# A change to a kernel

A Trainium2 kernel in raw Bass. Each change is traced through the code before it is run; then its result is given, and at the end why.

## The inputs

From the reference program:

~~~python
kernel_name = 'mk_prb_d1_jaxref_r2_07ff84'
_drawn_inputs = setup_inputs
def setup_inputs(seed: int=0):
    np.random.seed(seed)
    _w = jnp.asarray
    def _L0_attn_setup():
        import jax, jax.numpy as jnp
        import numpy as np
        N_HEAD = 16
        Q_DIM = 64
        V_DIM = 64
        WINDOW = 129
        DIL = 1
        key = jax.random.key(seed)
        ks = jax.random.split(key, 9)
        B, N, E = (1, 1024, 512)
        s = 0.02
        return {'x': jax.random.normal(ks[0], (B, N, E), jnp.float32), 'Wq': jax.random.normal(ks[1], (E, N_HEAD * Q_DIM), jnp.float32) * s, 'bq': jax.random.normal(ks[2], (N_HEAD * Q_DIM,), jnp.float32) * s, 'Wk': jax.random.normal(ks[3], (E, N_HEAD * Q_DIM), jnp.float32) * s, 'bk': jax.random.normal(ks[4], (N_HEAD * Q_DIM,), jnp.float32) * s, 'Wv': jax.random.normal(ks[5], (E, N_HEAD * V_DIM), jnp.float32) * s, 'bv': jax.random.normal(ks[6], (N_HEAD * V_DIM,), jnp.float32) * s, 'Wo': jax.random.normal(ks[7], (N_HEAD * V_DIM, E), jnp.float32) * s, 'bo': jax.random.normal(ks[8], (E,), jnp.float32) * s}
    _L0_attn_in = _L0_attn_setup()
    def _L0_ffn_setup():
        import jax, jax.numpy as jnp
        import numpy as np
        D_MODEL = 512
        M = 64
        INNER = 16
        key = jax.random.key(seed)
        ks = jax.random.split(key, 9)
        def init(k, shape, fan_in):
            bound = 1.0 / np.sqrt(fan_in)
            return jax.random.uniform(k, shape, jnp.float32, -bound, bound)
        x = jax.random.normal(ks[0], (16, 2048, D_MODEL), dtype=jnp.float32)
        Win = init(ks[1], (D_MODEL, M), D_MODEL)
        bin_ = init(ks[2], (M,), D_MODEL)
        W1 = init(ks[3], (M, INNER), 1)
        b1 = init(ks[4], (M, INNER), 1)
        W2 = init(ks[5], (M, INNER), INNER)
        b2 = init(ks[6], (M,), INNER)
        Wout = init(ks[7], (M, D_MODEL), M)
        bout = init(ks[8], (D_MODEL,), M)
        return {'x': x, 'Win': Win, 'bin_': bin_, 'W1': W1, 'b1': b1, 'W2': W2, 'b2': b2, 'Wout': Wout, 'bout': bout}
    _L0_ffn_in = _L0_ffn_setup()
    _d = {'L0_attn_x': _L0_attn_in['x'], 'L0_attn_Wq': _L0_attn_in['Wq'], 'L0_attn_bq': _L0_attn_in['bq'], 'L0_attn_Wk': _L0_attn_in['Wk'], 'L0_attn_bk': _L0_attn_in['bk'], 'L0_attn_Wv': _L0_attn_in['Wv'], 'L0_attn_bv': _L0_attn_in['bv'], 'L0_attn_Wo': _L0_attn_in['Wo'], 'L0_attn_bo': _L0_attn_in['bo'], 'L0_ffn_Win': _L0_ffn_in['Win'], 'L0_ffn_bin_': _L0_ffn_in['bin_'], 'L0_ffn_W1': _L0_ffn_in['W1'], 'L0_ffn_b1': _L0_ffn_in['b1'], 'L0_ffn_W2': _L0_ffn_in['W2'], 'L0_ffn_b2': _L0_ffn_in['b2'], 'L0_ffn_Wout': _L0_ffn_in['Wout'], 'L0_ffn_bout': _L0_ffn_in['bout']}
    _x0 = _d['L0_attn_x']
    _d['L0_attn_x'] = jax.random.normal(jax.random.fold_in(jax.random.key(seed), 1), (8, 1024, 512), dtype=_x0.dtype)
    del _x0
    return _d
def setup_inputs(seed=0):
    import zlib
    import numpy as np
    out = dict(_drawn_inputs(seed))
    spreads = {}
    factors = {'L0_attn_bq': 25.596,
     'L0_attn_bk': 41.617,
     'L0_attn_bv': 4.228,
     'L0_attn_bo': 3.025,
     'L0_ffn_bin_': 8.0}
    for name, (base, spread) in spreads.items():
        noise = np.random.default_rng([zlib.crc32(name.encode()), seed]).standard_normal(out[name].shape)
        drawn = base * np.exp(spread * noise) if base else spread * noise
        out[name] = jnp.asarray(drawn.astype(out[name].dtype))
    for name, factor in factors.items():
        out[name] = (out[name] * factor).astype(out[name].dtype)
    return out
~~~

## The kernel

This version passes the check below. Parts that the changes do not touch are left out, as marked.

~~~python
from contextlib import ExitStack
import concourse.bass as bass
from concourse import mybir
F32 = mybir.dt.float32
F32R = mybir.dt.float32r
F16 = mybir.dt.float16
AXIS_X = mybir.AxisListType.X
ALU = mybir.AluOpType
ACT = mybir.ActivationFunctionType
P = 128
def band_attention_ffn(nc, x, Wq, bq, Wk, bk, Wv, bv, Wo, bo, Win, bin_, W1, b1, W2, b2, Wout, bout, out):
    B, N, E = x.shape
    HD = Wq.shape[1]
    D = 64
    PAIRS = HD // P
    M, INNER = W1.shape
    T = N // P
    KC = E // P
# ... lines 19 to 25 left out
    assert (E, N, HD, M, B) == (4 * P, 8 * P, 1024, 64, 8) and HALF + P <= WIN
    with ExitStack() as ctx:
        def sb(name, shape, dt=F32):
            return ctx.enter_context(nc.sbuf_tensor(name, shape, dt))
        def bank(name):
            return ctx.enter_context(nc.psum_tensor(name, [P, 512], F32))
        def sem(name):
            return ctx.enter_context(nc.semaphore(name))
        acc = sb("acc", [P, 2, T, E])
        xn = sb("xn", [P, T, E])
        ffn = xn[:].rearrange("p t e -> p (t e)")
        ffn_s, ffn_g = ffn[:, 0:LINE], ffn[:, LINE:2 * LINE]
        ffn_h = [ffn[:, 2 * LINE:3 * LINE], ffn[:, 3 * LINE:4 * LINE]]
# ... lines 39 to 48 stand in the diff
        wo_kept = nc.dram_tensor("wo_kept", [PAIRS, P, 2, E], F16, kind="Internal").ap()
        qT = [sb(f"qT_{part}", [P, N], F32R) for part in ("hi", "lo")]
        kT = [sb(f"kT_{part}", [P, N + 2 * HALF], F32R) for part in ("hi", "lo")]
        vT = sb("vT", [P, N])
        v = sb("v", [P, T, 2, 2, D], F16)
        probs = sb("probs", [P, 2, T, WIN])
        pT = [[sb(f"pT{i}_{part}", [P, 2 * LINE], F16) for part in ("hi", "lo")] for i in range(2)]
        o_part = [sb(f"o_part{i}", [P, LINE]) for i in range(2)]
        o_sum = [sb(f"o_sum{i}", [P, LINE]) for i in range(2)]
        oT = [sb(f"oT_{part}", [P, N], F16) for part in ("hi", "lo")]
        mask = sb("mask", [P, WIN])
        ident = sb("ident", [P, P])
        bias_row = sb("bias_row", [P, E])
        bias_2 = sb("bias_2", [P, E])
# ... lines 63 to 65 left out
        top, top_used, top_inv, top_dif = sb("top", [P, 5]), sb("top_used", [P, 5]), sb("top_inv", [P, 5]), sb("top_dif", [P, 5])
        w_scale, win_scale, win_unit = sb("w_scale", [P, PAIRS + 2, 4]), sb("win_scale", [P, 1]), sb("win_unit", [P, 2])
# ... lines 68 to 70 left out
        ones = sb("ones", [P, P])
        squares = sb("squares", [P, 5, E], F16)
        win_raw = sb("win_raw", [P, KC, M])
        win = sb("win", [P, KC, 2, M], F16)
        wout_raw = sb("wout_raw", [P, E])
        wout = [sb(f"wout_{part}", [P, E], F32R) for part in ("hi", "lo")]
# ... lines 77 to 87 left out
        ps = [bank(f"ps{i}") for i in range(8)]
        SCORE_BANK = ((2, 4), (3, 1), (7, 2), (0, 4))
        V_BANK, VT_BANK = (5, 2), (4, 6)
        QK_BANK = (6, 5, 7, 7)
        OUT_BANK = (5, 1, 1, 3, 7, 1, 6, 0)
        PT_BANK = ((1, 6), (0, 4), (0, 2), (6, 3))
        PV_BANK = (5, 1, 2, 3)
        XT_BANK = (7, 2, 2, 4, 7, 5, 3, 2)
        FIRST_XT_BANK = (7, 2, 0, 4)
# ... lines 97 to 110 stand in the diff
        ident_set, mask_set, bias_sum = sem("ident_set"), sem("mask_set"), sem("bias_sum")
        ln_stats, ln_agg, ln_eps = sem("ln_stats"), sem("ln_agg"), sem("ln_eps")
        ln_rstd, ln_shift = sem("ln_rstd"), sem("ln_shift")
        xn_ready, xn_first = sem("xn_ready"), sem("xn_first")
        xT_done, xT_hi, xT_lo = sem("xT_done"), sem("xT_hi"), sem("xT_lo")
        w_hi, w_lo = sem("w_hi"), sem("w_lo")
        wo_hi, wo_lo = sem("wo_hi"), sem("wo_lo")
        v_proj, v_in, v_stat, v_centered = sem("v_proj"), sem("v_in"), sem("v_stat"), sem("v_centered")
        v_back_ready = sem("v_back_ready")
        v_T, v_hi, v_lo = sem("v_T"), sem("v_hi"), sem("v_lo")
        qk_proj, qk_hi, qk_lo = sem("qk_proj"), sem("qk_hi"), sem("qk_lo")
        scored, masked, max_ready = sem("scored"), sem("masked"), sem("max_ready")
        exp_done, l_ready, inv_ready, norm_ready = sem("exp_done"), sem("l_ready"), sem("inv_ready"), sem("norm_ready")
        l_scaled = sem("l_scaled")
        w_top = [sem(f"w_top_{s}") for s in ("v", "q", "k", "o", "win")]
        top_sum, top_ready, root_ready, top_split = sem("top_sum"), sem("top_ready"), sem("root_ready"), sem("top_split")
        win_top_sum, win_top_ready, win_root_ready = sem("win_top_sum"), sem("win_top_ready"), sem("win_root_ready")
        win_top_split, w_scaled, win_scaled = sem("win_top_split"), sem("w_scaled"), sem("win_scaled")
        ones_set, bias_squares = sem("ones_set"), sem("bias_squares")
        bias_ready, unit_s_ready, unit_o_ready = sem("bias_ready"), sem("unit_s_ready"), sem("unit_o_ready")
        win_unit_ready, w_raised, wo_raised = sem("win_unit_ready"), sem("w_raised"), sem("wo_raised")
        normed, p_T, pT_hi, pT_lo = sem("normed"), sem("p_T"), sem("pT_hi"), sem("pT_lo")
        pv_done, o_half, o_summed, oT_hi, oT_lo = (sem(s) for s in ("pv_done", "o_half", "o_summed", "oT_hi", "oT_lo"))
        out_done, out_added = sem("out_done"), sem("out_added")
        bias_added = sem("bias_added")
        ffn_in, ffn_half, ffn_s_in = sem("ffn_in"), sem("ffn_half"), sem("ffn_s_in")
        ffn_relu, ffn_acc, ffn_g_hi, ffn_g_lo = sem("ffn_relu"), sem("ffn_acc"), sem("ffn_g_hi"), sem("ffn_g_lo")
        ffn_out, ffn_added = sem("ffn_out"), sem("ffn_added")
        hi, lo = 0, 1
        PASSES = [(hi, hi), (hi, lo), (lo, hi)]
        V_, Q_, K_ = 0, 1, 2
        x_d = x.rearrange("b (t p) e -> b p t e", p=P)
        out_d = out.rearrange("b (t p) e -> b p t e", p=P)
        w_d = [m.rearrange("(k p) (h c) -> h p k c", p=P, c=P) for m in (Wv, Wq, Wk)]
        wo_d = Wo.rearrange("(h p) e -> h p e", p=P)
# ... lines 146 to 157 stand in the diff
            return 4 * tp + 2 * h + i
        def tiles_of(half):
            return range(4 * half, 4 * half + 4)
        def xT_bank(b, i):
            return FIRST_XT_BANK[i] if b == 0 and i < KC else XT_BANK[i]
        def wait_for_rows(engine, b, half):
# ... lines 164 to 168 left out
        def run_steps(engine, step):
            for k in range(PAIRS):
                step(k, 0, k, attend=k >= 1, out_proj=k >= 2, split=True, split_next=k < PAIRS - 1)
            for b in range(1, B - 1):
                for k in range(PAIRS):
                    step(b * PAIRS + k, b, k)
            for k in range(PAIRS):
                step((B - 1) * PAIRS + k, B - 1, k, last=True)
            step(B * PAIRS, B, 0, proj=False, last=True)
            step(B * PAIRS + 1, B, 1, proj=False, attend=False, last=True)
        block = ctx.enter_context(nc.Block())
# ... lines 180 to 186 stand in the diff
            def load_kept(n, i, pair):
# ... lines 188 to 197 stand in the diff
            def load_output_kept(n, pair):
                sp.wait_ge(out_done, T * (n - 1))
                sp.wait_ge(wo_got, 16 * (n - 1))
                sp.dma_start(wo_split[:], wo_kept[pair]).then_inc(wo_got, 16)
            def store(b, half):
                tiles = slice(4 * half, 4 * half + 4)
                sp.wait_ge(out_added, b * PAIRS * T + (PAIRS - 1) * T + 4 * half + 4)
                sp.dma_start(out_d[b][:, tiles], acc[:, b % 2, tiles]).then_inc(stored[half], 16)
            def load_x(b, half):
                if b - 1 > 0:
                    sp.wait_ge(stored[half], 16 * (b - 1))
                tiles = slice(4 * half, 4 * half + 4)
                sp.dma_start(acc[:, b % 2, tiles], x_d[b][:, tiles]).then_inc(x_in[half], 16)
            def load_network(u):
                rows = slice(u * M, u * M + M)
                sp.dma_start(ffn_bin[rows], bin_.rearrange("(m o) -> m o", o=1)).then_inc(const_in, 16)
                for dst, src in ((w1c, W1), (b1c, b1), (w2c, W2)):
                    sp.dma_start(dst[rows], src).then_inc(const_in, 16)
                sp.dma_start(b2c[rows], b2.rearrange("(m o) -> m o", o=1)).then_inc(const_in, 16)
                sp.dma_start(wout_raw[rows], Wout).then_inc(const_in, 16)
# ... lines 218 to 231 stand in the diff
                writes = k == 1 and out_proj
                if split:
                    if k in (2, 3):
# ... lines 235 to 249 stand in the diff
                if k == 3 and not last:
                    load_x(b + 1, 1)
                if loads_next:
                    load_kept(n, V_, next_pair)
                if k == 1 and proj:
# ... lines 255 to 257 left out
                if loads_next:
                    load_kept(n, Q_, next_pair)
                    load_kept(n, K_, next_pair)
# ... lines 261 to 264 left out
            run_steps(sp, step)
            for t in range(T):
                sp.wait_ge(out_added, (B - 1) * PAIRS * T + (PAIRS - 1) * T + t + 1)
                sp.dma_start(out_d[B - 1][:, t], acc[:, (B - 1) % 2, t]).then_inc(stored[t // 4], 16)
            for half in range(2):
                sp.wait_ge(stored[half], 16 * (B + 3))
            for half in range(2):
                sp.wait_ge(x_in[half], 16 * (B - 1))
        @block.gpsimd
        def _(pool):
            pool.memset(ident[:], 0.0).then_inc(pool_set, 1)
            pool.memset(minus_half[:], -0.5).then_inc(pool_set, 1)
            pool.memset(ones[:], 1.0).then_inc(ones_set, 1)
            pool.wait_ge(pool_set, 1)
            pool.affine_select(out=ident[:], in_=ident[:], compare_op=ALU.not_equal, fill=1.0, base=0,
                               pattern=[[-1, P]], channel_multiplier=1).then_inc(ident_set, 1)
            def inverse_deviation(tiles, done):
                pool.wait_ge(ln_eps, done)
# ... lines 283 to 304 stand in the diff
            pool.wait_ge(pool_set, 4)
            pool.affine_select(out=mask[:], in_=mask[:], compare_op=ALU.is_ge, fill=0.0, base=2 * HALF,
                               pattern=[[-1, WIN]], channel_multiplier=1).then_inc(mask_set, 1)
            pool.wait_ge(const_in, 16 * N_CONST)
            pool.tensor_tensor(bias_row[:], bias_row[:], bias_2[:], ALU.add).then_inc(bias_sum, 1)
            pool.wait_ge(bias_sum, 1)
            def step(n, b, k, proj=True, attend=True, split=False, split_next=False, last=False, **_):
                j = n - 1
                def normalise_weights(half):
                    pool.wait_ge(norm_ready, 2 * j + half + 1)
                    for h in range(2):
                        for t in tiles_of(half):
                            c = column(t // 2, h, t % 2)
                            pool.tensor_scalar(probs[:, h, t], probs[:, h, t], inv_l[:, c:c + 1], neg_e[:, c:c + 1],
                                               ALU.mult, ALU.add).then_inc(normed, 1)
                def output_low(half):
                    cols = slice(half * LINE, half * LINE + LINE)
                    pool.wait_ge(oT_hi, 2 * j + half + 1)
                    pool.tensor_tensor(oT[lo][:, cols], o_sum[half][:], oT[hi][:, cols], ALU.subtract) \
# ... lines 324 to 331 left out
                if 0 < n <= PAIRS:
                    inverse_root(tops_of_step(n), top_ready, scaled_in(n), root_ready)
# ... lines 334 to 337 left out
                if n == 0:
                    inverse_root(tops_of_step(0), top_ready, scaled_in(0), root_ready)
                if split_next:
                    split_low(n + 1, V_)
                    split_low(n + 1, Q_)
# ... lines 343 to 350 left out
                if k == 5 and not last:
                    inverse_deviation(slice(0, T), b + 3)
                if k == 1 and proj and b > 0:
                    add_biases(3)
                if attend:
# ... lines 356 to 387 stand in the diff
                    act.wait_ge(ffn_g_lo, b)
                act.activation(xn[:, t], acc[:, b % 2, t], ACT.Identity, bias=shift[:, t:t + 1],
                               scale=rstd[:, t:t + 1]).then_inc(xn_ready, 1)
            def x_high(b, i):
                half, c = i // KC, i % KC
                act.wait_ge(xT_done, T * b + i + 1)
                act.activation(xT[hi][:, c, half * LINE:half * LINE + LINE], ps[xT_bank(b, i)][:], ACT.Copy) \
                    .then_inc(xT_hi, 1)
            for i, m in enumerate((bv, bq, bk)):
                rows = slice(i * PAIRS, i * PAIRS + PAIRS)
                act.dma_start(bias_rows[rows], m.rearrange("(h p) -> h p", p=P)).then_inc(bias_rows_in, 16)
            act.wait_ge(bias_T, 1)
            act.activation(bias_qkv[:, V_].rearrange("p h o -> p (h o)"), ps[BIAS_BANK][:, 0:PAIRS],
                           ACT.Copy, scale=X_SCALE * V_SCALE).then_inc(bias_in, 1)
            act.activation(bias_qkv[:, Q_:].rearrange("p i h o -> p (i h o)"),
                           ps[BIAS_BANK][:, PAIRS:3 * PAIRS], ACT.Copy, scale=X_SCALE).then_inc(bias_in, 1)
            weights_top(0, V_)
            weights_top(0, Q_)
# ... lines 406 to 422 stand in the diff
                    act.wait_ge(max_ready, 4 * j + tp + 1)
                    for h in range(2):
                        for i in range(2):
                            c, t = column(tp, h, i), 2 * tp + i
                            act.activation(probs[:, h, t], probs[:, h, t], ACT.Exp, bias=neg_max[:, c:c + 1],
                                           accum_out=row_sum[:, c:c + 1])
                    cols = slice(4 * tp, 4 * tp + 4)
                    act.activation(e0[:, cols], neg_max[:, cols], ACT.Exp).then_inc(exp_done, 1)
                def gather(half):
                    rows, other = (slice(0, M), slice(M, P)) if half == 0 else (slice(M, P), slice(0, M))
# ... lines 433 to 437 left out
                    act.activation(ffn_part[rows], ps[FFN_IN_BANK[half]][other], ACT.Identity, bias=ffn_bin[rows],
                                   scale=win_unit[rows, 1:2]).then_inc(ffn_half, 1)
                def relu(q):
# ... lines 441 to 444 left out
                    act.activation(ffn_h[q % 2], ffn_s, ACT.Relu, bias=b1c[:, q:q + 1], scale=w1c[:, q:q + 1]) \
                        .then_inc(ffn_relu, 1)
                def network_high():
                    act.wait_ge(ffn_acc, INNER * b + INNER)
                    act.activation(ffn_g_parts[hi][:], ffn_g, ACT.Copy).then_inc(ffn_g_hi, 1)
                def value_lines(half):
                    act.wait_ge(v_proj, 2 * n + half + 1)
                    src = ps[V_BANK[half]]
                    if half == 0:
                        act.activation(vT[:, HALF:HALF + LINE], src[:], ACT.Identity, scale=V_SCALE,
                                       accum_out=v_sums[:, 0:1]).then_inc(v_in, 1)
                    else:
                        act.activation(vT[:, HALF + LINE:N], src[:, 0:LINE - HALF], ACT.Identity, scale=V_SCALE,
                                       accum_out=v_sums[:, 1:2])
                        act.activation(vT[:, 0:HALF], src[:, LINE - HALF:LINE], ACT.Identity, scale=V_SCALE,
                                       accum_out=v_sums[:, 2:3]).then_inc(v_in, 1)
                def qk_high(s):
# ... lines 462 to 467 left out
                    act.activation(dst[:, half * LINE:half * LINE + LINE], ps[QK_BANK[s]][:], ACT.Identity,
                                   bias=bias_scaled[:, Q_ + s % 2, k:k + 1]).then_inc(qk_hi, 1)
# ... lines 470 to 475 left out
                def output_half(u):
# ... lines 477 to 482 left out
                    act.activation(o_part[h][rows], ps[PV_BANK[u]][D - h * D:2 * D - h * D], ACT.Identity,
                                   bias=v_back[rows], scale=1.0 / P_SCALE).then_inc(o_half, 1)
# ... lines 485 to 490 left out
                def values_high(i):
                    act.wait_ge(v_T, 2 * n + i + 1)
                    act.activation(v[:, 4 * i:4 * i + 4, :, hi, :].rearrange("p c h d -> p (c h) d"),
                                   ps[VT_BANK[i]][:].rearrange("p (c d) -> p c d", d=D), ACT.Copy).then_inc(v_hi, 1)
# ... lines 495 to 625 left out
                    normalise(b + 1, 0)
                if attend:
                    output_high(1)
                if attend and n <= PAIRS:
                    act.wait_ge(w_scaled, output_scales_of(j))
                    if T * j > 0:
# ... lines 632 to 638 stand in the diff
                if split_next:
                    split_high(n + 1, K_)
            run_steps(act, step)
        @block.vector
        def _(dve):
            for part in (hi, lo):
                dve.memset(f32(kT[part][:, 0:HALF]), 0.0).then_inc(dve_set, 1)
                dve.memset(f32(kT[part][:, HALF + N:]), 0.0).then_inc(dve_set, 1)
            def statistics(b, t):
                if b > 0 and t % 4 == 0:
                    dve.wait_ge(x_in[t // 4], 16 * b)
                elif b == 0 and t % 2 == 0:
                    dve.wait_ge(x_quarter[t // 2], 16)
                dve.bn_stats(stats[:, t], acc[:, b % 2, t]).then_inc(ln_stats, 1)
            def mean_and_variance(tiles, seen, done):
                dve.wait_ge(ln_stats, seen)
                for t in tiles:
                    last = dve.bn_aggr(mean_var[:, t], stats[:, t])
                last.then_inc(ln_agg, 1)
                cols = slice(tiles[0], tiles[-1] + 1)
                dve.wait_ge(ln_agg, done)
                dve.tensor_scalar(var_eps[:, cols], mean_var[:, cols, 1], EPS, X_SCALE ** -2, ALU.add, ALU.mult) \
                    .then_inc(ln_eps, 1)
            def shift_rows(cols, done):
                dve.wait_ge(ln_rstd, done)
                dve.scalar_tensor_tensor(shift[:, cols], mean_var[:, cols, 0], -1.0, rstd[:, cols],
                                         ALU.mult, ALU.mult).then_inc(ln_shift, 1)
# ... lines 666 to 669 left out
            def x_low(b, i):
# ... lines 671 to 673 left out
                dve.tensor_tensor(xT[lo][:, c, cols], ps[xT_bank(b, i)][:], xT[hi][:, c, cols], ALU.subtract) \
                    .then_inc(xT_lo, 1)
            def read_tops(cols, bank, done, count, ready):
                dve.wait_ge(done, count)
                dve.tensor_scalar(top_used[:, cols], ps[bank][:, TOP_COLUMN + cols.start:TOP_COLUMN + cols.stop],
                                  W_TOP ** -2, (W_FLOOR / W_TOP) ** 2, ALU.mult, ALU.max).then_inc(ready, 1)
            def power_of_two(cols, scale, split, ready, count):
                dve.scalar_tensor_tensor(top_dif[:, cols], top_inv[:, cols], ONE_BIT, top_inv[:, cols],
                                         ALU.mult, ALU.subtract).then_inc(split, 1)
                dve.wait_ge(split, count)
                dve.scalar_tensor_tensor(scale, top_inv[:, cols], ONE_BIT, top_dif[:, cols],
                                         ALU.mult, ALU.subtract).then_inc(ready, 1)
            def step_scales(n):
                cols = tops_of_step(n)
                dve.wait_ge(root_ready, scaled_in(n))
                power_of_two(cols, w_scale[:, n + 1, cols], top_split, w_scaled, scaled_in(n))
                if n < PAIRS - 1:
                    biases_and_unit(n + 1)
                if n > 0:
                    output_unit(n - 1)
            def output_unit(pair):
                dve.wait_ge(w_scaled, output_scales_of(pair))
                dve.scalar_tensor_tensor(unit_part[:, 1:2], w_scale[:, pair, V_:V_ + 1], X_SCALE * V_SCALE,
                                         w_scale[:, pair + 2, 3:4], ALU.mult, ALU.mult).then_inc(unit_o_ready, 1)
# ... lines 698 to 737 stand in the diff
            dve.tensor_scalar(win[:, :, hi], win_raw[:], win_scale[:], None, ALU.mult).then_inc(dve_set, 1)
            dve.tensor_scalar(win_unit[:, 0:1], win_scale[:], X_SCALE, None, ALU.mult).then_inc(win_unit_ready, 1)
            dve.wait_ge(dve_set, 5)
            dve.scalar_tensor_tensor(win[:, :, lo], win_raw[:], win_scale[:], win[:, :, hi],
                                     ALU.mult, ALU.subtract).then_inc(win_ready, 1)
            dve.wait_ge(win_unit_ready, 1)
            dve.reciprocal(win_unit[:, 1:2], win_unit[:, 0:1]).then_inc(win_unit_ready, 1)
            def split_network_out():
                dve.wait_ge(const_in, 16 * N_CONST)
                dve.tensor_copy(wout[hi][:], wout_raw[:]).then_inc(dve_set, 1)
                dve.wait_ge(dve_set, 6)
                dve.tensor_tensor(wout[lo][:], wout_raw[:], f32(wout[hi][:]), ALU.subtract).then_inc(wout_ready, 1)
            def step(n, b, k, proj=True, attend=True, out_proj=True, split_next=False, last=False, **_):
                j, o = n - 1, n - 2
                parity = (b + 1) % 2 if k < 2 else b % 2
                def mask_scores(tp):
# ... lines 754 to 758 left out
                    for h in range(2):
                        for i in range(2):
                            c, t = column(tp, h, i), 2 * tp + i
                            dve.tensor_tensor_reduce(out=probs[:, h, t],
# ... lines 763 to 765 left out
                                                     accum_out=row_max[:, c:c + 1]).then_inc(masked, 1)
                    dve.wait_ge(masked, 16 * j + 4 * tp + 4)
                    cols = slice(4 * tp, 4 * tp + 4)
                    dve.tensor_scalar(neg_max[:, cols], row_max[:, cols], -1.0, None, ALU.mult).then_inc(max_ready, 1)
                def denominators(half):
                    cols = slice(T * half, T * half + T)
                    dve.wait_ge(exp_done, 4 * j + 2 * half + 2)
                    dve.scalar_tensor_tensor(row_l[:, cols], e0[:, cols], float(N - WIN), row_sum[:, cols],
                                             ALU.mult, ALU.add).then_inc(l_ready, 1)
                    dve.wait_ge(l_ready, 2 * j + half + 1)
                    dve.tensor_scalar(row_s[:, cols], row_l[:, cols], 1.0 / P_SCALE, None, ALU.mult).then_inc(l_scaled, 1)
# ... lines 777 to 779 left out
                    dve.scalar_tensor_tensor(neg_e[:, cols], e0[:, cols], -1.0, inv_l[:, cols],
                                             ALU.mult, ALU.mult).then_inc(norm_ready, 1)
                def add_output(t):
# ... lines 783 to 787 left out
                    dve.scalar_tensor_tensor(acc[:, parity, t], ps[OUT_BANK[t]][:],
                                             unit_o[:, o % PAIRS:o % PAIRS + 1], acc[:, parity, t],
                                             ALU.mult, ALU.add).then_inc(out_added, 1)
                def network_line(half):
                    rows = slice(half * M, half * M + M)
                    dve.wait_ge(ffn_half, 2 * b + half + 1)
                    dve.scalar_tensor_tensor(ffn_s[rows], ps[FFN_IN_BANK[half]][rows], win_unit[rows, 1:2],
                                             ffn_part[rows], ALU.mult, ALU.add).then_inc(ffn_s_in, 1)
                def hidden(q):
# ... lines 797 to 799 left out
                    if q == 0:
                        dve.tensor_scalar(ffn_g, ffn_h[0], w2c[:, 0:1], b2c[:], ALU.mult, ALU.add).then_inc(ffn_acc, 1)
# ... lines 802 to 816 left out
                def qk_low(s):
# ... lines 818 to 823 left out
                    dve.scalar_tensor_tensor(part[lo], ps[QK_BANK[s]][:], bias_scaled[:, Q_ + s % 2, k:k + 1],
                                             f32(part[hi]), ALU.add, ALU.subtract).then_inc(qk_lo, 1)
                def weights_low(u, c):
                    cols = slice(c * LINE, c * LINE + LINE)
                    dve.wait_ge(pT_hi, 8 * j + 2 * u + c + 1)
                    dve.tensor_tensor(pT[u % 2][lo][:, cols], ps[PT_BANK[u][c]][:], pT[u % 2][hi][:, cols],
                                      ALU.subtract).then_inc(pT_lo, 1)
                def output_sum(u):
# ... lines 832 to 836 left out
                    dve.scalar_tensor_tensor(o_sum[half][rows], ps[PV_BANK[u]][rows], 1.0 / P_SCALE,
                                             o_part[h][rows], ALU.mult, ALU.add).then_inc(o_summed, 1)
                def centre_values():
# ... lines 840 to 844 left out
                    dve.tensor_scalar(v_new[:], v_mean[:, 1:2], 1.0 / N, None, ALU.mult).then_inc(v_stat, 1)
                    dve.wait_ge(v_stat, 3 * n + 3)
                    dve.tensor_scalar(vT[:], vT[:], v_new[:], None, ALU.subtract).then_inc(v_centered, 1)
                def values_low(i):
                    part = [v[:, 4 * i:4 * i + 4, :, p, :].rearrange("p c h d -> p (c h) d") for p in (hi, lo)]
                    dve.wait_ge(v_hi, 2 * n + i + 1)
                    dve.tensor_tensor(part[lo], ps[VT_BANK[i]][:].rearrange("p (c d) -> p c d", d=D), part[hi],
                                      ALU.subtract).then_inc(v_lo, 1)
# ... lines 853 to 1015 left out
        def _(pe):
# ... lines 1017 to 1019 left out
            def transpose_x(b, i):
                wait_for_rows(pe, b, i // KC)
                for t in tiles_of(i // KC):
                    last = transpose_tile(b, i, t)
                last.then_inc(xT_done, 1)
            def sum_tops(cols, bank, pair, done):
                out = ps[bank][:, TOP_COLUMN + cols.start:TOP_COLUMN + cols.stop]
                weights = cols.start < 3
                last = pe.matmul(out, ones[:], top[:, cols], start=True, stop=not weights, skip_group_check=True)
                if weights:
                    biases = slice(cols.start, min(cols.stop, 3))
                    last = pe.matmul(ps[bank][:, TOP_COLUMN + biases.start:TOP_COLUMN + biases.stop], ones[:],
                                     bias_squared[:, biases, pair], start=False, stop=True, skip_group_check=True)
                last.then_inc(done, 1)
            def sum_step_tops(n, bank):
                if n < PAIRS - 1:
                    for i in (V_, Q_, K_):
                        pe.wait_ge(w_top[i], n + 2)
                if n > 0:
                    pe.wait_ge(w_top[3], n)
                sum_tops(tops_of_step(n), bank, n + 1, top_sum)
            pe.wait_ge(ident_set, 1)
            for i in range(WARM_UP):
                pe.transpose(ps[V_BANK[0]][:, 0:P], ident[:], ident[:])
            pe.wait_ge(bias_rows_in, 16 * 3)
# ... lines 1045 to 1063 stand in the diff
                ln_next = proj and not last
                def scores(tp):
                    if tp == 0:
                        pe.wait_ge(qk_lo, 4 * j + 4)
                    for i in range(2):
                        t = 2 * tp + i
                        for a, (qp, kp) in enumerate(PASSES):
                            for h in range(2):
                                rows = slice(h * D, h * D + D)
                                last = pe.matmul(ps[SCORE_BANK[tp][h]][:, i * WIN:i * WIN + WIN],
# ... lines 1074 to 1076 left out
                def project(i, half, done, dst):
                    if split:
                        pe.wait_ge(w_lo, 3 * n + i + 1)
                    else:
                        pe.wait_ge(w_got[i], 16 * (n + 1))
                    for c in range(KC):
                        if n == 0 and i == V_ and half == 0:
                            pe.wait_ge(xT_lo, c + 1)
                        for a, (wp, xp) in enumerate(PASSES):
                            last = pe.matmul(dst[:], w[wp][:, i, c], xT[xp][:, c, half * LINE:half * LINE + LINE],
                                             start=(c == 0 and a == 0), stop=(c == KC - 1 and a == 2))
# ... lines 1088 to 1090 left out
                def project_out(t):
                    if t == 0 and o < PAIRS:
                        pe.wait_ge(wo_lo, o + 1)
# ... lines 1094 to 1154 left out
                if proj:
                    if k == 0 and b > 0:
                        pe.wait_ge(xT_lo, T * b + KC)
# ... lines 1158 to 1175 left out
                if attend:
# ... lines 1177 to 1182 left out
                    if n == 1:
                        pe.wait_ge(ffn_s_in, 2 * b + 2)
                        pe.wait_ge(top_ready, scaled_in(0))
# ... lines 1186 to 1191 left out
                if proj:
                    if n >= 1:
                        pe.wait_ge(v_lo, 2 * j + 2)
                    if n == 0:
                        pe.wait_ge(win_top_ready, 1)
# ... lines 1197 to 1254 left out
                if out_proj:
# ... lines 1256 to 1263 left out
                    if n <= PAIRS:
                        pe.wait_ge(top_ready, scaled_in(n))
# ... lines 1266 to 1332 left out
                if attend:
# ... lines 1334 to 1356 left out
                    if n == 1:
                        pe.wait_ge(top_ready, scaled_in(n))
# ... lines 1359 to 1411 left out
~~~

## The check

Each version is built for the chip and then run in the instruction-level simulator with its race detector on. The run must end, and the outputs must be finite and agree with the reference within bounds. A version can fail by a data race, a semaphore race, a deadlock, NaN or inf, wrong values, a read of memory that it has not written, or a refusal by the build. The simulator fills memory that was never written with NaN and refuses most reads of bytes that still belong to an earlier tile. The race detector takes semaphore waits and drains, with what follows from them, as order. Queue order serves between TensorE's matmuls and transposes, except in the row-tile case below; on another engine it does not order a compute instruction's write after an earlier compute instruction's read, whatever the distance. It also counts as data races, when nothing orders them, two engines on one PSUM bank and 32-partition quadrant, reads included; two matmuls from different row tiles of one tiling mode into one bank and quadrant; and two Pool instructions in which different Q7 cores both read or both write the same 16 partitions, the cores being counted from each operand's start partition. A wait on an engine's compute instruction covers its earlier compute instructions. Most reads of SBUF or PSUM bytes last written under another tensor's name are refused, padding included.

## Change 1, to the kernel above

~~~diff
--- before.py
+++ after.py
@@ -39,10 +39,10 @@
         ffn_part = ffn[:, 4 * LINE:5 * LINE]
         ffn_g_parts = [sb(f"ffn_g_{part}", [P, LINE], F32R) for part in ("hi", "lo")]
         xT = [sb(f"xT_{part}", [P, KC, N], F16) for part in ("hi", "lo")]
-        w_raw = sb("w_raw", [P, 3, KC, P])
+        w_raw = sb("w_raw", [P, 2, 3, KC, P])
         w_split = sb("w_split", [P, 3, 2, KC, P], F16)
         w = [w_split[:, :, part] for part in range(2)]
-        wo_raw = sb("wo_raw", [P, E])
+        wo_raw = sb("wo_raw", [P, 2, E])
         wo_split = sb("wo_split", [P, 2, E], F16)
         wo = [wo_split[:, part] for part in range(2)]
         w_kept = nc.dram_tensor("w_kept", [PAIRS, P, 3, 2, KC, P], F16, kind="Internal").ap()
@@ -97,14 +97,14 @@
         FFN_IN_BANK = (7, 3)
         FFN_OUT_BANK = ((0, 7), (1, 7), (2, 0), (7, 0))
         BIAS_BANK = 1
-        TOP_BANK, FIRST_TOP_BANK, TOP_COLUMN = 3, (1, 3, 6), 32
+        TOP_BANK, FIRST_TOP_BANK, TOP_COLUMN = 3, (1, 6), 32
         WARM_UP = 28
         bias_rows_in, win_in, const_in = sem("bias_rows_in"), sem("win_in"), sem("const_in")
         bias_T, bias_in = sem("bias_T"), sem("bias_in")
         x_quarter = [sem(f"x_quarter_{i}") for i in range(4)]
         x_in = [sem(f"x_in_{i}") for i in range(2)]
-        wo_in = sem("wo_in")
-        w_in = [sem(f"w_in_{s}") for s in "vqk"]
+        wo_in = [sem(f"wo_in_{s}") for s in range(2)]
+        w_in = [[sem(f"w_in_{s}{p}") for p in range(2)] for s in "vqk"]
         w_got, wo_got = [sem(f"w_got_{s}") for s in "vqk"], sem("wo_got")
         stored = [sem(f"stored_{i}") for i in range(2)]
         pool_set, dve_set, win_ready, wout_ready = sem("pool_set"), sem("dve_set"), sem("win_ready"), sem("wout_ready")
@@ -146,12 +146,12 @@
         N_CONST = 2 * 6 + 2
         def f32(a):
             return a.bitcast(F32)
-        def scales_of(pair, i):
-            return 1 if pair == 0 and i == V_ else 2 + pair
+        def scales_of(pair):
+            return pair + 1
         def output_scales_of(pair):
-            return 4 + pair
+            return pair + 3
         def scaled_in(step):
-            return step + 3
+            return step + 2
         def tops_of_step(n):
             return slice(0 if n < PAIRS - 1 else 3, 4 if 0 < n <= PAIRS else 3)
         def column(tp, h, i):
@@ -180,7 +180,7 @@
         @block.sync
         def _(sp):
             def load_raw(i, pair):
-                sp.dma_start(w_raw[:, i], w_d[i][pair]).then_inc(w_in[i], 16)
+                sp.dma_start(w_raw[:, pair % 2, i], w_d[i][pair]).then_inc(w_in[i][pair % 2], 16)
             def keep_weights(n, i, pair):
                 sp.wait_ge(w_lo, 3 * n + i + 1)
                 sp.dma_start(w_kept[pair][:, i], w_split[:, i]).then_inc(w_got[i], 16)
@@ -188,10 +188,10 @@
                 used, count = ((v_proj, 2 * n + 2), (qk_proj, 4 * n + 3), (qk_proj, 4 * n + 4))[i]
                 sp.wait_ge(used, count)
                 sp.dma_start(w_split[:, i], w_kept[pair][:, i]).then_inc(w_got[i], 16)
-            def load_output_raw(pair, splits):
-                if splits > 0:
-                    sp.wait_ge(wo_lo, splits)
-                sp.dma_start(wo_raw[:], wo_d[pair]).then_inc(wo_in, 16)
+            def load_output_raw(pair):
+                if pair > 1:
+                    sp.wait_ge(wo_lo, pair - 1)
+                sp.dma_start(wo_raw[:, pair % 2], wo_d[pair]).then_inc(wo_in[pair % 2], 16)
             def keep_output(n, pair):
                 sp.wait_ge(wo_lo, n)
                 sp.dma_start(wo_kept[pair], wo_split[:]).then_inc(wo_got, 16)
@@ -218,14 +218,16 @@
             for i in range(4):
                 sp.dma_start(acc[:, 0, 2 * i:2 * i + 2], x_d[0][:, 2 * i:2 * i + 2]).then_inc(x_quarter[i], 16)
                 if i == 1:
-                    load_raw(V_, 0)
-            load_raw(Q_, 0)
-            load_raw(K_, 0)
+                    for m in (V_, Q_, K_):
+                        load_raw(m, 0)
             sp.dma_start(win_raw[:], Win.rearrange("(k p) m -> p k m", p=P)).then_inc(win_in, 16)
             load_network(0)
             load_network(1)
             sp.dma_start(bias_row[:], bo.rearrange("(o e) -> o e", o=1).broadcast_to([P, E])).then_inc(const_in, 16)
             sp.dma_start(bias_2[:], bout.rearrange("(o e) -> o e", o=1).broadcast_to([P, E])).then_inc(const_in, 16)
+            for i in (V_, Q_, K_):
+                load_raw(i, 1)
+            load_output_raw(0)
             def step(n, b, k, proj=True, attend=True, out_proj=True, split=False, split_next=False, last=False):
                 next_pair = (k + 1) % PAIRS
                 loads_next = proj and not (last and k == PAIRS - 1)
@@ -235,15 +237,16 @@
                         load_x(b + 1, k - 2)
                     for i in (V_, Q_, K_):
                         keep_weights(n, i, k)
-                        if split_next:
-                            load_raw(i, k + 1)
+                        if k < PAIRS - 2:
+                            load_raw(i, k + 2)
                     if not split_next:
                         for i in (V_, Q_, K_):
                             sp.wait_ge(w_got[i], 16 * (n + 1))
                             load_kept(n, i, 0)
                     if attend:
                         keep_output(n, k - 1)
-                    load_output_raw(k, n)
+                    if split_next:
+                        load_output_raw(k + 1)
                     return
                 if k == 2:
                     store(b - 1, 1)
@@ -283,22 +286,21 @@
                 pool.tensor_tensor(rstd[:, tiles], var_eps[:, tiles], minus_half[:, tiles], ALU.pow).then_inc(ln_rstd, 1)
             def split_low(n, i):
                 pool.wait_ge(w_hi, 3 * n + i + 1)
-                pool.tensor_scalar(w_raw[:, i], w_raw[:, i], w_scale[:, n, i:i + 1], None, ALU.mult).then_inc(w_raised, 1)
+                pool.tensor_scalar(w_raw[:, n % 2, i], w_raw[:, n % 2, i], w_scale[:, n, i:i + 1], None, ALU.mult).then_inc(w_raised, 1)
                 pool.wait_ge(w_raised, 3 * n + i + 1)
-                pool.tensor_tensor(w[lo][:, i], w_raw[:, i], w[hi][:, i], ALU.subtract).then_inc(w_lo, 1)
+                pool.tensor_tensor(w[lo][:, i], w_raw[:, n % 2, i], w[hi][:, i], ALU.subtract).then_inc(w_lo, 1)
             def inverse_root(cols, ready, count, done):
                 pool.wait_ge(ready, count)
                 pool.tensor_tensor(top_inv[:, cols], top_used[:, cols], minus_half[:, cols], ALU.pow).then_inc(done, 1)
             pool.wait_ge(pool_set, 2)
             inverse_deviation(slice(0, 4), 1)
-            inverse_root(slice(0, 1), top_ready, 1, root_ready)
+            inverse_root(slice(0, 3), top_ready, 1, root_ready)
             split_low(0, V_)
-            inverse_root(slice(1, 3), top_ready, 2, root_ready)
+            split_low(0, Q_)
+            inverse_deviation(slice(4, T), 2)
+            split_low(0, K_)
+            inverse_root(slice(4, 5), win_top_ready, 1, win_root_ready)
             pool.memset(mask[:], 1.0).then_inc(pool_set, 1)
-            inverse_deviation(slice(4, T), 2)
-            inverse_root(slice(4, 5), win_top_ready, 1, win_root_ready)
-            split_low(0, Q_)
-            split_low(0, K_)
             pool.wait_ge(pool_set, 3)
             pool.affine_select(out=mask[:], in_=mask[:], compare_op=ALU.is_ge, fill=0.0, base=0,
                                pattern=[[1, WIN]], channel_multiplier=-1).then_inc(pool_set, 1)
@@ -356,32 +358,32 @@
                     output_low(1)
                 if attend and n <= PAIRS:
                     pool.wait_ge(wo_hi, j + 1)
-                    pool.tensor_scalar(wo_raw[:], wo_raw[:], w_scale[:, j + 2, 3:4], None, ALU.mult).then_inc(wo_raised, 1)
+                    pool.tensor_scalar(wo_raw[:, j % 2], wo_raw[:, j % 2], w_scale[:, j + 2, 3:4], None, ALU.mult).then_inc(wo_raised, 1)
                     pool.wait_ge(wo_raised, j + 1)
-                    pool.tensor_tensor(wo[lo][:], wo_raw[:], wo[hi][:], ALU.subtract).then_inc(wo_lo, 1)
+                    pool.tensor_tensor(wo[lo][:], wo_raw[:, j % 2], wo[hi][:], ALU.subtract).then_inc(wo_lo, 1)
                 if split_next:
                     split_low(n + 1, K_)
             run_steps(pool, step)
         @block.scalar
         def _(act):
             def weights_top(n, i):
-                act.wait_ge(w_in[i], 16 * (n + 1))
+                act.wait_ge(w_in[i][n % 2], 16 * (n // 2 + 1))
                 if n > 0:
-                    act.wait_ge(top_sum, scales_of(n - 1, K_))
-                act.activation(squares[:, i], w_raw[:, i].rearrange("p k c -> p (k c)"), ACT.Square,
+                    act.wait_ge(top_sum, scales_of(n - 1))
+                act.activation(squares[:, i], w_raw[:, n % 2, i].rearrange("p k c -> p (k c)"), ACT.Square,
                                accum_out=top[:, i:i + 1]).then_inc(w_top[i], 1)
             def output_top(pair):
-                act.wait_ge(wo_in, 16 * (pair + 1))
+                act.wait_ge(wo_in[pair % 2], 16 * (pair // 2 + 1))
                 if pair > 0:
                     act.wait_ge(top_sum, output_scales_of(pair - 1))
-                act.activation(squares[:, 3], wo_raw[:], ACT.Square, accum_out=top[:, 3:4]).then_inc(w_top[3], 1)
+                act.activation(squares[:, 3], wo_raw[:, pair % 2], ACT.Square, accum_out=top[:, 3:4]).then_inc(w_top[3], 1)
             def split_high(n, i):
-                act.wait_ge(w_scaled, scales_of(n, i))
+                act.wait_ge(w_scaled, scales_of(n))
                 if n > 0:
                     used, count = ((v_proj, 2 * n), (qk_proj, 4 * n - 1), (qk_proj, 4 * n))[i]
                     act.wait_ge(used, count)
                     act.wait_ge(w_got[i], 16 * n)
-                act.activation(w[hi][:, i], w_raw[:, i], ACT.Identity, scale=w_scale[:, n, i:i + 1]).then_inc(w_hi, 1)
+                act.activation(w[hi][:, i], w_raw[:, n % 2, i], ACT.Identity, scale=w_scale[:, n, i:i + 1]).then_inc(w_hi, 1)
             def normalise(b, t):
                 act.wait_ge(ln_shift, b + 2 if b > 0 else 1 + t // 4)
                 if b > 0:
@@ -406,17 +408,17 @@
             weights_top(0, K_)
             for t in (0, 1):
                 normalise(0, t)
+            split_high(0, V_)
             act.wait_ge(win_in, 16)
             act.activation(squares[:, 4, 0:KC * M], win_raw[:].rearrange("p k m -> p (k m)"), ACT.Square,
                            accum_out=top[:, 4:5]).then_inc(w_top[4], 1)
             x_high(0, 0)
-            split_high(0, V_)
+            split_high(0, Q_)
             for i in range(1, 4):
                 x_high(0, i)
-            split_high(0, Q_)
+            split_high(0, K_)
             for t in (4, 5):
                 normalise(0, t)
-            split_high(0, K_)
             def step(n, b, k, proj=True, attend=True, split=False, split_next=False, last=False, **_):
                 j = n - 1
                 def exps(tp):
@@ -632,7 +634,7 @@
                         act.wait_ge(out_done, T * j)
                     if j > 0:
                         act.wait_ge(wo_got, 16 * j)
-                    act.activation(wo[hi][:], wo_raw[:], ACT.Identity, scale=w_scale[:, j + 2, 3:4]).then_inc(wo_hi, 1)
+                    act.activation(wo[hi][:], wo_raw[:, j % 2], ACT.Identity, scale=w_scale[:, j + 2, 3:4]).then_inc(wo_hi, 1)
                 if n == 0:
                     split_high(n + 1, V_)
                     split_high(n + 1, Q_)
@@ -698,40 +700,37 @@
                 dve.wait_ge(unit_o_ready, 2 * pair + 1)
                 dve.reciprocal(unit_o[:, pair:pair + 1], unit_part[:, 1:2]).then_inc(unit_o_ready, 1)
             def biases_and_unit(pair):
-                dve.wait_ge(w_scaled, scales_of(pair, K_))
+                dve.wait_ge(w_scaled, scales_of(pair))
                 dve.tensor_tensor(bias_scaled[:, :, pair], bias_qkv[:, :, pair, 0], w_scale[:, pair, 0:3], ALU.mult) \
                     .then_inc(bias_ready, 1)
                 dve.scalar_tensor_tensor(unit_part[:, 0:1], w_scale[:, pair, Q_:Q_ + 1], X_SCALE ** 2,
                                          w_scale[:, pair, K_:K_ + 1], ALU.mult, ALU.mult).then_inc(unit_s_ready, 1)
                 dve.wait_ge(unit_s_ready, 2 * pair + 1)
                 dve.reciprocal(unit_s[:, pair:pair + 1], unit_part[:, 0:1]).then_inc(unit_s_ready, 1)
+            for t in tiles_of(0):
+                statistics(0, t)
+            mean_and_variance(tiles_of(0), 4, 1)
             dve.wait_ge(bias_in, 2)
             dve.scalar_tensor_tensor(bias_squared[:, V_], bias_qkv[:, V_, :, 0], (X_SCALE * V_SCALE * BIAS_TOP) ** -2,
                                      bias_qkv[:, V_, :, 0], ALU.mult, ALU.mult).then_inc(bias_squares, 1)
             dve.scalar_tensor_tensor(bias_squared[:, Q_:], bias_qkv[:, Q_:, :, 0], (X_SCALE * BIAS_TOP) ** -2,
                                      bias_qkv[:, Q_:, :, 0], ALU.mult, ALU.mult).then_inc(bias_squares, 1)
-            for t in tiles_of(0):
-                statistics(0, t)
-            mean_and_variance(tiles_of(0), 4, 1)
-            read_tops(slice(0, 1), FIRST_TOP_BANK[0], top_sum, 1, top_ready)
             shift_rows(slice(0, 4), 1)
-            dve.wait_ge(root_ready, 1)
-            power_of_two(slice(0, 1), w_scale[:, 0, 0:1], top_split, w_scaled, 1)
             first_rows(2)
             first_rows(3)
+            read_tops(slice(0, 3), FIRST_TOP_BANK[0], top_sum, 1, top_ready)
             statistics(0, 4)
+            dve.wait_ge(root_ready, 1)
+            power_of_two(slice(0, 3), w_scale[:, 0, 0:3], top_split, w_scaled, 1)
             x_low(0, 0)
             for i in range(1, 4):
                 statistics(0, 4 + i)
                 x_low(0, i)
-            read_tops(slice(1, 3), FIRST_TOP_BANK[1], top_sum, 2, top_ready)
             mean_and_variance(tiles_of(1), T, 2)
-            dve.wait_ge(root_ready, 2)
-            power_of_two(slice(1, 3), w_scale[:, 0, 1:3], top_split, w_scaled, 2)
+            read_tops(slice(4, 5), FIRST_TOP_BANK[1], win_top_sum, 1, win_top_ready)
             shift_rows(slice(4, T), 2)
             first_rows(6)
             first_rows(7)
-            read_tops(slice(4, 5), FIRST_TOP_BANK[2], win_top_sum, 1, win_top_ready)
             dve.wait_ge(win_root_ready, 1)
             power_of_two(slice(4, 5), win_scale[:], win_top_split, win_scaled, 1)
             dve.wait_ge(win_scaled, 1)
@@ -1045,19 +1044,17 @@
             pe.transpose(ps[BIAS_BANK][:, 0:3 * PAIRS], bias_rows[:], ident[0:3 * PAIRS, 0:3 * PAIRS]).then_inc(bias_T, 1)
             pe.wait_ge(ones_set, 1)
             pe.wait_ge(bias_squares, 2)
-            pe.wait_ge(w_top[V_], 1)
-            sum_tops(slice(0, 1), FIRST_TOP_BANK[0], 0, top_sum)
+            for i in (V_, Q_, K_):
+                pe.wait_ge(w_top[i], 1)
+            sum_tops(slice(0, 3), FIRST_TOP_BANK[0], 0, top_sum)
             for t, ready, count in ((2, xn_first, 1), (0, xn_ready, 1), (3, xn_first, 2), (1, xn_ready, 2)):
                 pe.wait_ge(ready, count)
                 for i in range(KC):
                     last = transpose_tile(0, i, t)
                     if t == 1:
                         last.then_inc(xT_done, 1)
-            pe.wait_ge(w_top[Q_], 1)
-            pe.wait_ge(w_top[K_], 1)
-            sum_tops(slice(1, 3), FIRST_TOP_BANK[1], 0, top_sum)
             pe.wait_ge(w_top[4], 1)
-            pe.matmul(ps[FIRST_TOP_BANK[2]][:, TOP_COLUMN + 4:TOP_COLUMN + 5], ones[:], top[:, 4:5], start=True, stop=True) \
+            pe.matmul(ps[FIRST_TOP_BANK[1]][:, TOP_COLUMN + 4:TOP_COLUMN + 5], ones[:], top[:, 4:5], start=True, stop=True) \
                 .then_inc(win_top_sum, 1)
             def step(n, b, k, proj=True, attend=True, out_proj=True, split=False, last=False, **_):
                 j, o = n - 1, n - 2
~~~

### Trace

1. Hunks in order.
   - `w_raw` becomes `[P, 2, 3, KC, P]` and `wo_raw` becomes `[P, 2, E]`: two slots by pair parity.
   - `FIRST_TOP_BANK` goes from (1, 3, 6) to (1, 6).
   - `wo_in` becomes two semaphores and `w_in` becomes 3 x 2.
   - `output_scales_of` and `scaled_in` each drop by one; `scales_of` loses `i` and drops by one except for V of pair 0, which stays 1.
   - SP: `load_raw` and `load_output_raw` use slot `pair % 2`. Pair 1 weights and output pair 0 load in the prologue; step k loads weights k+2 and output k+1.
   - Pool: prologue reordered, one root over columns 0:3, slots in `split_low` and the output split.
   - ACT: slots, new wait counts, `split_high` calls moved earlier.
   - DVE: bias squares after the first statistics; one `read_tops(0:3)`; win tops earlier.
   - PE: one `sum_tops(0:3)` before the transposes; win tops in bank 6.

2. Space. `w_raw` grows by 3 x 4 x 128 x 4 = 6144 bytes and `wo_raw` by 2048. The large tensors sum to about 172 KiB, with `acc` 32 KiB and `xn`, `xT`, `probs` 16 KiB each (WIN taken as 256, two per bank). The Trainium skill's SBUF page gives about 208 KiB usable, so 30-odd KiB remain for the small unprinted tensors. Four more semaphores on roughly 110 stay under the 256 on the core, of which some are reserved.

3. Do the lowered counts match? `top_sum` gets 1 from the prologue, then one per step: step 0 makes 2, step n makes n+2, which is `scaled_in(n)`. Weights of pair n+1 are summed in step n, so pair p has count p+1 = `scales_of(p)`; pair 0 has 1. Output pair p is summed in step p+1, count p+3 = `output_scales_of(p)`. At the end, step 8 gives 10 and output pair 7 expects 10. `top_ready`, `root_ready`, `top_split` and `w_scaled` also advance once in the prologue. The counts agree.

4. Is `top` overwritten while PE reads it? `weights_top(n, i)` waits `top_sum` >= n: for n=1 that is the prologue sum, for n=7 it is step 5, count 7. `output_top(pair)` waits pair+2, the sum of step `pair`, which consumed output pair-1. Both the square scratch and column writes follow the last reader.

5. Slot reuse for weights. The prologue loads pairs 0 and 1. Step k issues `load_raw(i, k + 2)` for k = 0..5, covering pairs 2..7, after `keep_weights` has waited `w_lo >= 3 * n + i + 1`. At k=0, V: `w_lo` >= 1 means Pool's subtract on slot 0 finished; Pool had waited `w_hi` 1, hence ACT's scale and its earlier square are done too. At k=3 the same with `w_lo` >= 10 for pair 3, slot 1. At k=5, pair 7 overwrites pair 5. Could two loads share a semaphore in flight? `w_in[i][0]` goes to 32 only after ACT's wait for 16 led through `w_hi` and `w_lo` to SP. `weights_top` waits 16*(n//2+1): 16, 16, 32, 32, ..., 64. Closed.

6. Slot reuse for the output weights. Pair 0 and pair 1 have fresh slots. Pair p > 1 waits `wo_lo` >= p-1, which is the finished split of pair p-2. Step k loads pair k+1 for k = 0..6, so pairs 1..7 all arrive. The `wo_in` counts 16*(pair//2+1) match, and pair 2's increments follow ACT's wait for pair 0 through `wo_hi` and `wo_lo`. In step k this wait, `wo_lo` >= k, equals what `keep_output(n, k - 1)` already required, so SP gains no new block. ACT, Pool and the final scale all use `j % 2`, pair j. No wrong slot.

7. Can the new prologue deadlock?
   - PE: the bias transpose, `bias_squares` 2, three `w_top`, then the sum, then transposes.
   - DVE: four statistics, `ln_eps` 1, then `bias_in` 2. ACT emits `bias_in` before its squares, needing only the PE bias transpose. The squares of the bias then release PE.
   - Pool: `ln_eps` 1 gives `ln_rstd` 1; then it waits `top_ready` 1.
   - DVE: `shift_rows`, `first_rows(2)` and `(3)`, `read_tops` on `top_sum` 1, then `root_ready` 1 from Pool, then `w_scaled` 1.
   - ACT: normalises tiles 0 and 1 on `ln_shift` 1, then `split_high(0, V_)` on `w_scaled` 1.
   The body of `first_rows` is left out and unchanged; its callers stay after `shift_rows`. The first half closes.

8. Second half of the prologue. ACT then squares `win_raw`, does `x_high(0, 0)` on `xT_done` (PE needs only xn rows already made), and `split_high(0, Q_)`. Pool's `split_low(0, Q_)` waits `w_hi` 2, which follows; then it waits `ln_eps` 2. DVE's four `x_low` need ACT's four `x_high`, none of which waits Pool. DVE makes `ln_eps` 2, then waits `win_top_sum`, for which PE needs `w_top[4]`, already issued on ACT. `shift_rows(.., 2)` needs Pool's `ln_rstd` 2, placed before `split_low(0, K_)`. ACT's K split precedes `normalise(0, 4)`, so Pool gets `w_hi` 3 and then serves the win root, which DVE awaits last. There is no cycle.

9. PSUM. Bank 1 holds the bias transpose in columns 0:24. The new sum starts at column 32 after `bias_squares` 2, which follows `bias_in` 2, so ACT's reads of bank 1 are over. The PSUM page of the Trainium skill says a `first_mm` write clears bits, not data, for the bank; the second matmul hits exactly the same three columns and accumulates. DVE reads them after `top_sum` 1, while PE moves to banks 7, 2, 0, 4. Later use of bank 1 by scores lies behind `w_lo`, hence behind `w_scaled` and that read. Bank 6 holds the win column; the retained `pe.wait_ge(win_top_ready, 1)` in step 0 guards it, although the exact users around it are left out. Bank 3 loses a prologue user.

10. Small vectors. Could Pool's step-0 write of `top_inv[:, 0:3]` meet DVE's prologue read? Pool's `top_ready` 2 wait comes from a DVE instruction after `power_of_two`, and a wait covers earlier ones. `top_dif` is rewritten after `root_ready` 2, which derives from the same chain. `top_used` is rewritten after DVE itself saw `root_ready` 1. Column 4 is separate throughout. The mask memset moves, but `pool_set` 3 and 4 keep their order.

11. Legality and values. Slices such as `w_raw[:, n % 2, i]` are `[P, KC, P]` from partition 0 and contiguous along the row; the Pool operands are all SBUF. The root now covers three columns, as step 0 already does. Scales are the same formula per column, so values should not shift.

12. Forecast. No fault met in the printed lines. The riskiest new access is the prefetch into `w_raw[:, pair % 2, i]` two pairs ahead; `sp.wait_ge(w_lo, 3 * n + i + 1)` in `keep_weights` closes it. Residual doubt rests in left-out callers of the changed helpers. The version is expected to pass.

Verdict before the run: it passes the check (chance of passing: 88 in 100).

### Result

The version passed the check. It also gave the right result on a Trainium2 chip.

## Why change 1 passed

A near version failed with a semaphore race:

~~~text
SemaphoreRace: SP (I-74) increments semaphore 112:w_in_v from 16 to 32 and is not ordered after Activation (I-2457)'s wait for it >= 16, which can be met by SP (I-54) (incremented it to 16) and also by this update: on hardware the wait may pass after either.
~~~

From that version to this one:

~~~diff
--- before.py
+++ after.py
@@ -104,6 +104,6 @@
         x_quarter = [sem(f"x_quarter_{i}") for i in range(4)]
         x_in = [sem(f"x_in_{i}") for i in range(2)]
-        wo_in = sem("wo_in")
-        w_in = [sem(f"w_in_{s}") for s in "vqk"]
+        wo_in = [sem(f"wo_in_{s}") for s in range(2)]
+        w_in = [[sem(f"w_in_{s}{p}") for p in range(2)] for s in "vqk"]
         w_got, wo_got = [sem(f"w_got_{s}") for s in "vqk"], sem("wo_got")
         stored = [sem(f"stored_{i}") for i in range(2)]
@@ -181,5 +181,5 @@
         def _(sp):
             def load_raw(i, pair):
-                sp.dma_start(w_raw[:, pair % 2, i], w_d[i][pair]).then_inc(w_in[i], 16)
+                sp.dma_start(w_raw[:, pair % 2, i], w_d[i][pair]).then_inc(w_in[i][pair % 2], 16)
             def keep_weights(n, i, pair):
                 sp.wait_ge(w_lo, 3 * n + i + 1)
@@ -192,5 +192,5 @@
                 if pair > 1:
                     sp.wait_ge(wo_lo, pair - 1)
-                sp.dma_start(wo_raw[:, pair % 2], wo_d[pair]).then_inc(wo_in, 16)
+                sp.dma_start(wo_raw[:, pair % 2], wo_d[pair]).then_inc(wo_in[pair % 2], 16)
             def keep_output(n, pair):
                 sp.wait_ge(wo_lo, n)
@@ -368,5 +368,5 @@
         def _(act):
             def weights_top(n, i):
-                act.wait_ge(w_in[i], 16 * (n + 1))
+                act.wait_ge(w_in[i][n % 2], 16 * (n // 2 + 1))
                 if n > 0:
                     act.wait_ge(top_sum, scales_of(n - 1))
@@ -374,5 +374,5 @@
                                accum_out=top[:, i:i + 1]).then_inc(w_top[i], 1)
             def output_top(pair):
-                act.wait_ge(wo_in, 16 * (pair + 1))
+                act.wait_ge(wo_in[pair % 2], 16 * (pair // 2 + 1))
                 if pair > 0:
                     act.wait_ge(top_sum, output_scales_of(pair - 1))
~~~

The easiest place to break is the weight load signal. The change issues `load_raw(i, 1)` in the SP prologue with no wait after `load_raw(m, 0)`, so two loads of one matrix can be in flight.

The near version counted both on one `w_in[i]`. Its message names `w_in_v`: SP (I-74) raises it from 16 to 32, unordered with Activation (I-2457)'s wait for 16, which SP (I-54) is meant to meet. The pairs are not named, but the counts fix them: SP issues V's pair 0 first and pair 1 second, so I-54, which makes 16, loads pair 0, and I-74, which makes 32, loads pair 1; `16 * (n + 1)` is 16 only in `weights_top(0, V_)`.

In this version `.then_inc(w_in[i][pair % 2], 16)` gives each slot its own semaphore, and `act.wait_ge(w_in[i][n % 2], 16 * (n // 2 + 1))` waits on that slot. The next load on a slot, pair k + 2, follows `sp.wait_ge(w_lo, 3 * n + i + 1)`, reached only through Activation's earlier wait on that slot. Before the change, the load of pair k + 1 also came after that `w_lo` wait, so one semaphore sufficed.

The message names one order that would make the increment safe, after the wait; after the increments that the wait counted would do too, and SP's prologue waits for neither. The Trainium skill's DMA page gives the hardware ground: engines finish independently, so two transfers sharing a semaphore can fill its count early; it advises one per in-flight slot. The near version on a chip: not run.

The trace in hindsight. The forecast was right. Step 5 decided it: it asked "Could two loads share a semaphore in flight?" and closed it through `w_hi` and `w_lo`, with waits of 16, 16, 32, 32 up to 64, which recount correctly. The run without deadlock or race settles the doubts left on `first_rows` (step 7), the bank 6 users (step 9) and the unprinted callers (step 12) for the simulator; step 2's space estimate left small tensors unprinted, and the build accepted them. The correct chip result is separate evidence.

To carry over. When a change prefetches a second load before the first is consumed, and the consumer waits for the first load alone, check that the two loads do not count on one semaphore unless the second is ordered after the first's increments, and that the next load on each semaphore is ordered after the consumer's wait for the previous one or after the increments which that wait counted.
